# A change to a kernel

A Trainium2 kernel in raw Bass. Each change is traced through the code before it is run; then its result is given, and at the end why.

## The inputs

From the reference program:

~~~python
kernel_name = 'mk_adaln_attn_ffn_d1_seqx_r4_95f5b3'
~~~

The reference program's inputs, by name, type and shape:

~~~text
x: float32 [64, 64, 256]
condB_deltat: float32 [64]
itok_B_0_2: int32 [64]
L0_cond_amplitudes: float32 [64]
L0_cond_frequencies: float32 [64]
L0_attn_W_qkv: float32 [768, 256]
L0_attn_W_o: float32 [256, 256]
L0_attn_log_gamma: float32 [16]
L0_cond2_W1: float32 [256, 64]
L0_cond2_b1: float32 [64]
L0_cond2_v: float32 [64]
L0_ffn_clip_x: float32 [1]
L0_ffn_clip_down: float32 [1]
L0_ffn_w_gate: float32 [704, 256]
L0_ffn_w_up: float32 [704, 256]
L0_ffn_w_down: float32 [256, 704]
~~~

## The kernel

This version passes the check below. Parts that the changes do not touch are left out, as marked.

~~~python
from contextlib import ExitStack
import numpy as np
import concourse.bass as bass
from concourse import mybir
ALU = mybir.AluOpType
ACT = mybir.ActivationFunctionType
AX = mybir.AxisListType
F32 = mybir.dt.float32
F32R = mybir.dt.float32r
BF16 = mybir.dt.bfloat16
I32 = mybir.dt.int32
I8 = mybir.dt.int8
P = 128
B, S, D = 64, 64, 256
NH, DK = 16, 16
NA = 64
NI = 704
TOK = B * S
DC = D // P
HC = NH // DC
QR = HC // 2
HW = D // 2
PP = 4
TG = PP * P
G = TOK // TG
NPAIR = TOK // P
IC = -(-NI // P)
LAST = IC - 1
IH = NI - LAST * P
TB = 1024
NB = TOK // TB
U = 2 * LAST + 1
V = LAST + 1
LENT, LENT_LAST = (3, 5), (3,)
DVE_FIRST = (1, 4)
QMAX = 127.0
LN_EPS = 1e-5
NEG = 1e30
TWO_PI = 2.0 * np.pi
# ... lines 40 to 42 left out
ROUND = 1.5 * 2.0**23
RSQRT_SEED = float(0x5F3759DF)
NEWTON = 3
def build(nc, x, x_t, deltat, kinds, amp, freq, w_qkv_t, w_o_t, log_gamma, w1, b1, v, clip_x, clip_down, w_gate, w_up, w_down, out):
# ... lines 47 to 49 left out
    cs_dram = nc.dram_tensor("cs_dram", [2, TOK], F32).ap()
    x1_dram = nc.dram_tensor("x1_dram", [D, TOK], F32).ap()
    x1_u = x1_dram.rearrange("(c p) (n t) -> n p c t", p=P, t=512)
    with ExitStack() as ctx:
        def sb(name, shape, dt=F32):
            return ctx.enter_context(nc.sbuf_tensor(name, shape, dt))
        def sem(name):
            return ctx.enter_context(nc.semaphore(name))
        psum = ctx.enter_context(nc.psum_tensor("psum", [P, 8 * 512], F32))
        bank = [psum[:, 512 * i:512 * i + 512] for i in range(8)]
        arena = sb("arena", [P, NB * U * 512])
        at = [0]
        def carve(n):
            at[0] += n
            return arena[:, at[0] - n:at[0]]
# ... lines 65 to 71 left out
        x1 = [carve(PP * D).rearrange("p (n d) -> p n d", n=PP) for _ in range(2)]
# ... lines 73 to 76 left out
        pn, pT = (carve(PP * S).rearrange("p (q j) -> p q j", q=2) for _ in range(2))
# ... lines 78 to 83 left out
        def span(v):
            return 1024 if v < LAST else 512
        def hid_step(n, v):
            return arena[:, bass.ds(512 * (U * n + 2 * v), span(v))]
# ... lines 88 to 91 left out
        def raw(rows, cols, dt=F32):
            n = rows * cols * (1 if dt == I8 else 4) // 4
            at_raw[0] += n
            return pooled[:, at_raw[0] - n:at_raw[0]].bitcast(dt).rearrange("p (r d) -> p r d", r=rows)
# ... lines 96 to 119 left out
        gT = [sb(f"guT{i}", [P, DC, NI], BF16) for i in range(2)]
        gT5 = [sb(f"guT5{i}", [P, DC, 2, P], BF16) for i in range(2)]
# ... lines 122 to 124 left out
        identb = sb("identb", [P, P], BF16)
# ... lines 126 to 155 left out
        gu_ints = [early_ints[:, i * IC * D:(i + 1) * IC * D].rearrange("p (r d) -> p r d", r=IC) for i in range(2)]
# ... lines 157 to 173 left out
        xl_ok, yl_ok, wl_ok = sem("xl_ok"), sem("yl_ok"), sem("wl_ok")
# ... lines 175 to 186 left out
        s_mm, dec_done, y_mm, yT_ok, o_mm, x1_done = (sem(n) for n in ("s_mm", "dec_done", "y_mm", "yT_ok", "o_mm", "x1_done"))
        x1T_tr, x1T0_ok, x1T1_ok, w1_mm, tanh_ok, sv_mm = (sem(n) for n in ("x1T_tr", "x1T0_ok", "x1T1_ok", "w1_mm", "tanh_ok", "sv_mm"))
        rs_ok, tables_ok = sem("rs_ok"), sem("tables_ok")
        s_sub, ex_ok, p_ok, p_tr, pT_ok, pl_mm, pl_cp, pl_ok = (sem(n) for n in ("s_sub", "ex_ok", "p_ok", "p_tr", "pT_ok", "pl_mm", "pl_cp", "pl_ok"))
        gu_int, gu_tr, gu_ok, d_int, d_tr, dT_ok = (
            sem(n) for n in ("gu_int", "gu_tr", "gu_ok", "d_int", "d_tr", "dT_ok"))
# ... lines 193 to 199 left out
        TRIG, SMALL = 16 * 3, 16 * 8
        S_BANK = [4, 5, 6, 7]
        NS = DC * QR
        Y_BANK = [[bank[4], bank[5]], [bank[6], bank[7]]]
        K_BANK, Q_BANK, V_BANK = bank[0:2], bank[2:4], bank[0:2]
        scratch = bank[0].rearrange("q (i k) -> q i k", k=PP * NH)
        def o_bank(g, h):
            return bank[(1 if g < G - 1 else 2) + h]
        def x1T_bank(c):
            return bank[2:4] if c < G - 1 else bank[0:2]
        def pT_bank(c):
            return bank[2] if c < G - 2 else bank[3]
        def w1_bank(c):
            return bank[3] if c < G - 1 else bank[2]
        def sv_bank(c):
            return bank[2] if c < G - 1 else bank[3]
        def pool_bank(c):
            return bank[0:2] if c < G - 1 else bank[4:6]
        def pool_rows(y, c):
            return y[:, :, TG * c:TG * c + TG].rearrange("q k (p b j) -> q b k p j", b=2, j=S)
        def y_psum(b, half):
            return Y_BANK[half][b][:, 0:D].rearrange("q (c n t) -> q c n t", c=DC, n=2)
        def y_part(y, b, half):
            return y[:, :, :].rearrange("q c (n b t) -> q b c n t", n=PP, b=2)[:, b, :, 2 * half:2 * half + 2, :]
        def gate_bank(v):
            return psum[:, 2048 * (v % 2):2048 * (v % 2) + span(v)]
        def up_bank(v):
            return psum[:, 2048 * (v % 2) + 1024:2048 * (v % 2) + 1024 + span(v)]
        def is_lent(v, last):
            return v in (LENT_LAST if last else LENT)
        def own(n, v, last):
            return (V - len(LENT)) * n + sum(not is_lent(w, last) for w in range(v)) + 1
        def lent(n, v, last):
            return len(LENT) * n + sum(is_lent(w, last) for w in range(v)) + 1
        def made(engine, n, v, last):
            if is_lent(v, last):
                engine.wait_ge(hl_ok, lent(n, v, last))
            else:
                engine.wait_ge(h_ok, own(n, v, last))
        def before(n, v, last):
            return (n, v - 2, last) if v >= 2 else (n - 1, v + V - 2, False)
        @block.sync
        def _(sp):
# ... lines 243 to 251 left out
            for i, w in enumerate((w_gate, w_up)):
                sp.dma_start(raw_gu[i][:, 0:LAST, :], w[0:LAST * P, :].rearrange("(i p) d -> p i d", p=P)).then_inc(ld_gu[i], 16)
                for b in range(2):
                    sp.dma_start(raw_gu[i][IH * b:IH * b + IH, LAST, :], w[LAST * P:NI, :]).then_inc(ld_gu[i], 16)
            sp.dma_start(raw_d, w_down.rearrange("(c p) i -> p c i", p=P)).then_inc(ld_d, 16)
            sp.dma_start(clip[:, 0:1], clip_x.partition_broadcast(P)).then_inc(ld_small, 16)
# ... lines 258 to 263 left out
            sp.dma_start(xres[:, :, :], x_g[0]).then_inc(xres_in, 16)
            def rows(g):
                sp.wait_ge(rot_done, g)
                sp.dma_start(xinT, xt_g[g]).then_inc(xin_in, 16)
            def cosines(g):
                for k in range(2):
                    sp.dma_start(cs_rows[:, k, :], cs_dram[k, bass.ds(TG * g, TG)].partition_broadcast(P)).then_inc(cs_in, 16)
            def residuals(g):
                sp.wait_ge(x1_done, 2 * g)
                sp.dma_start(xres[:, :, :], x_g[g]).then_inc(xres_in, 16)
            def store_x1(c):
                sp.wait_ge(x1T0_ok, c + 1)
                sp.wait_ge(x1T1_ok, c + 1)
                sp.dma_start(x1_u[c], x1T[:, :, :]).then_inc(x1_out, 16)
# ... lines 278 to 308 left out
            def link(ins):
                count[0] += 1
                ins.then_inc(pool_c, 1)
                pool.wait_ge(pool_c, count[0])
# ... lines 313 to 350 left out
            def low_x(g):
                for k in range(DC):
                    pool.wait_ge(xT_ok, DC * g + k + 1)
                    pool.tensor_tensor(xT_lo[:, k, :], xrotT[:, k, :], xT[:, k, :].bitcast(F32), ALU.subtract).then_inc(xl_ok, 1)
            def allowed(c):
                def by_kind(k):
                    return kind[:, k, PP * c:PP * c + PP].unsqueeze(2).to_broadcast([P, PP, S])
                def cols(k):
                    return base[:, k, :].unsqueeze(1).to_broadcast([P, PP, S])
# ... lines 360 to 398 left out
            def multiply(n, last):
                for v in range(V):
                    if is_lent(v, last):
                        pool.wait_ge(up_ok, lent(n, v, last))
                        pool.tensor_tensor(hid_step(n, v), up[:, 0:span(v)], silu_2[:, v % 2, 0:span(v)], ALU.mult).then_inc(hl_ok, 1)
# ... lines 404 to 407 left out
        def _(act):
# ... lines 409 to 420 left out
            def link(ins):
                count[0] += 1
                ins.then_inc(act_c, 1)
                act.wait_ge(act_c, count[0])
            def integers(raw, ints_8, ints, inv, signal):
                for r in range(raw.shape[1]):
                    ins = act.activation(ints_8[:, r, :], raw[:, r, :], ACT.Identity, scale=inv[:, r:r + 1])
                link(ins)
                act.activation(ints, ints_8, ACT.Copy).then_inc(signal, 1)
            def up_weights(c):
                act.wait_ge(gu_tr, DC + c + 1)
                o = bank[6 + c][:, :].bitcast(BF16)
                act.activation(gT[1][:, c, :], o[:, 0:NI], ACT.Copy).then_inc(gu_ok, 1)
                for b in range(2):
                    act.activation(gT5[1][:, c, b, IH * b:IH * b + IH], o[:, LAST * P:NI], ACT.Copy).then_inc(gu_ok, 1)
            def down_weights(part):
                if part == 0:
                    act.wait_ge(d_tr, 1)
                    act.activation(dT[:, 0:4, :], bank[0][:, :].bitcast(BF16), ACT.Copy).then_inc(dT_ok, 1)
                    return
                last_rows = bank[1][:, :].bitcast(BF16)
                act.activation(dT[:, 4, :], last_rows[:, 0:D], ACT.Copy).then_inc(dT_ok, 1)
                for b in range(2):
                    half = slice(IH * b, IH * b + IH)
                    act.activation(dT[half, LAST + b, :], last_rows[half, D:2 * D], ACT.Copy).then_inc(dT_ok, 1)
            def k_copies(g, k):
                act.wait_ge(k_mm, DC * g + k + 1)
                act.activation(ksq[:, k, :], K_BANK[k][:, :], ACT.Square).then_inc(ksq_ok, 1)
                act.activation(kT[:, k, :], K_BANK[k][:, :], ACT.Copy).then_inc(kT_ok, 1)
            def q_copies(g, c):
                act.wait_ge(q_mm, DC * g + c + 1)
                for odd in range(2):
                    act.activation(qblk[:, c, odd, :], Q_BANK[c][:, :], ACT.Identity, scale=pmask[:, odd:odd + 1]).then_inc(q_ok, 1)
            def y_copy(g, half):
                act.wait_ge(y_mm, 2 * g + half + 1)
                for b in range(2):
                    act.activation(y_part(yT, b, half), y_psum(b, half), ACT.Copy).then_inc(yT_ok, 1)
            def next_x(g):
                act.wait_ge(rot_done, g + 1)
                act.wait_ge(v_mm, 2 * g)
                for k in range(DC):
                    act.activation(xT[:, k, :], xrotT[:, k, :], ACT.Copy).then_inc(xT_ok, 1)
            def x1_columns(c, k):
                act.wait_ge(x1T_tr, DC * c + k + 1)
                act.wait_ge(x1_out, 16 * c)
                act.activation(x1T[:, k, :], x1T_bank(c)[k][:, :], ACT.Copy).then_inc((x1T0_ok, x1T1_ok)[k], 1)
            def weights_t(c):
                act.wait_ge(p_tr, c + 1)
                act.activation(pT[:, :, :].rearrange("p q j -> p (q j)"), pT_bank(c)[:, 0:PP * S], ACT.Copy).then_inc(pT_ok, 1)
            def hidden_tanh(c):
                act.wait_ge(w1_mm, c + 1)
                act.activation(tanhT, w1_bank(c)[:, 0:TG // 2], ACT.Tanh, bias=b1_col[:, 0:1]).then_inc(tanh_ok, 1)
            def exponents(c):
                act.wait_ge(s_sub, c + 1)
                act.activation(ex[:, :, :], sm[:, :, :], ACT.Exp).then_inc(ex_ok, 1)
            def pooled_rows(c):
                act.wait_ge(pl_mm, c + 1)
                for b in range(2):
                    if c == G - 1:
                        act.wait_ge(pl_ok, G - 1 + b + 1)
                    act.activation(pool_rows(pooledT, c)[:, b], pool_bank(c)[b].rearrange("q (k p j) -> q k p j", k=DC, j=S),
                                   ACT.Copy).then_inc(pl_cp, 1)
            act.wait_ge(consts, 1)
            act.wait_ge(pmask_ok, 1)
            for k in range(DC):
                act.wait_ge(xT_tr, k + 1)
# ... lines 487 to 496 left out
            for g in range(G):
# ... lines 498 to 521 left out
                if g + 1 < G:
                    k_copies(g + 1, 1)
                    q_copies(g + 1, 0)
                y_copy(g, 1)
                if g == G - 1:
                    weights_t(c)
                    pooled_rows(c)
                if g + 1 < G:
                    q_copies(g + 1, 1)
                if g == 0:
                    act.wait_ge(d_sc_ok, 1)
                    integers(raw_d, d_8, d_ints[:, :, :], d_amax[:, 1, :], d_int)
                if g == 1:
                    act.wait_ge(g_sc_ok[0], 1)
                    integers(raw_gu[0], gu_8[0], gu_ints[0], g_inv[:, 0, :], gu_int)
            x1_columns(G - 1, 0)
            up_weights(0)
            hidden_tanh(G - 1)
            up_weights(1)
            exponents(G - 1)
            down_weights(0)
            weights_t(G - 1)
            down_weights(1)
            act.activation(table[:, :], f_col[:, :], ACT.Silu)
            pooled_rows(G - 1)
            def round_rows(i, k):
                act.activation(q8[:, k, :].rearrange("p (c t) -> p c t", c=DC), pooledT[:, :, bass.ds(512 * i, 512)],
                               ACT.Identity, scale=x_sc[:, 4:5]).then_inc(q8_ok, 1)
            def widen_rows(i, k):
                act.wait_ge(q8_ok, i)
                act.activation(xq[:, :, bass.ds(512 * i, 512)], q8[:, k, :].rearrange("p (c t) -> p c t", c=DC),
                               ACT.Copy).then_inc(xq_ok, 1)
            act.wait_ge(xs_ok, 1)
            round_rows(1, 1)
            widen_rows(1, 1)
            def gates(n, first, last):
                for v in range(V):
                    act.wait_ge(g_mm, V * n + v + 1)
# ... lines 560 to 592 left out
        def _(pe):
            pe.wait_ge(consts, 1)
            def parts(o, n, hi, lo, w_hi, w_lo, low_ready, signal, stationary_w):
                def mm(w, x, k, start=False, stop=False):
                    return pe.matmul(o, w(k), x(k), start=start, stop=stop) if stationary_w else pe.matmul(o, x(k), w(k), start=start, stop=stop)
                for k in range(n):
                    mm(w_hi, hi, k, start=(k == 0))
                    mm(w_lo, hi, k)
                low_ready()
                for k in range(n):
                    last = mm(w_hi, lo, k, stop=(k == n - 1))
                if signal is not None:
                    last.then_inc(signal, 1)
            def scores(g, c):
# ... lines 607 to 609 left out
                for p in range(PP):
                    for b in range(2):
                        t = p * P + b * S
                        for r in range(QR):
# ... lines 614 to 618 left out
                            if p == PP - 1 and b == 1:
                                mm.then_inc(s_mm, 1)
            def values(g, half, i, c):
                if i == 0 and c == 0:
                    pe.wait_ge(v_ok, PP * g + 2 * half + 2)
                    pe.wait_ge(dec_done, NS * g + NS)
                p = 2 * half + i
                at_y = (c * 2 + i) * S
                for odd in range(2):
                    for b in range(2):
                        rows = slice(S * b, S * b + S)
                        for r in range(QR):
                            at_v = (c * QR + r) * 64 + odd * 32
                            last = pe.matmul(Y_BANK[half][b][32 * r:32 * r + 32, at_y:at_y + S], vpad[rows, p, at_v:at_v + 32],
                                             dec[rows, c, r, p, odd * S:odd * S + S], start=(odd == 0), stop=(odd == 1))
                if i == 1 and c == DC - 1:
                    last.then_inc(y_mm, 1)
            def project(g, p):
                pe.wait_ge(yT_ok, 4 * g + 2 * (p // 2) + 2)
                if p == 0 and g < G - 1:
                    pe.wait_ge(kT_ok, DC * (g + 1) + DC)
                elif p == 0:
                    pe.wait_ge(s_sub, g)
                if p == 2 and g < G - 1:
                    pe.wait_ge(q_ok, 2 * DC * (g + 1) + 2)
                tokens = slice(p * P, p * P + P)
                parts(o_bank(g, p // 2)[:, (p % 2) * D:(p % 2) * D + D], DC, lambda c: yT[:, c, tokens], lambda c: yT_lo[:, c, tokens],
                      lambda c: woT[:, c, :], lambda c: woT_lo[:, c, :], lambda: pe.wait_ge(yl_ok, 4 * g + 2 * (p // 2) + 2), o_mm if p % 2 else None, False)
            def pool_tokens(c):
                pe.wait_ge(pT_ok, c + 1)
                for k in range(DC):
                    for p in range(PP):
                        for b in range(2):
                            rows = slice(S * b, S * b + S)
                            at_p = k * TG // 2 + p * S
                            last = pe.matmul(pool_bank(c)[b][:, at_p:at_p + S], x1[c % 2][rows, p, k * P:k * P + P],
                                             pT[rows, p // 2, (p % 2) * S:(p % 2) * S + S], start=True, stop=True)
                last.then_inc(pl_mm, 1)
            def x1_rows(c):
                pe.wait_ge(x1_done, 2 * c + 2)
                if c == G - 1:
                    pe.wait_ge(pl_cp, 2 * (G - 1))
                for k in range(DC):
                    for p in range(PP):
                        last = pe.transpose(x1T_bank(c)[k][:, p * P:p * P + P], x1[c % 2][:, p, k * P:k * P + P], ident[:, :])
                    last.then_inc(x1T_tr, 1)
            def weights_turn(c):
                pe.wait_ge(p_ok, c + 1)
                if c < G - 2:
                    pe.wait_ge(x1T0_ok, c + 2)
                for q in range(2):
                    last = pe.transpose(pT_bank(c)[:, q * P:q * P + P], pn[:, q, :], ident[:, :])
                last.then_inc(p_tr, 1)
            def hidden_layer(c):
                pe.wait_ge(ld_small, SMALL)
                pe.wait_ge(x1T0_ok, c + 1)
                pe.wait_ge(x1T1_ok, c + 1)
                for k in range(DC):
                    for h in range(2):
                        last = pe.matmul(w1_bank(c)[NA * h:NA * h + NA, 0:TG // 2], w1_sb[:, k, :], x1T[:, k, TG // 2 * h:TG // 2 * (h + 1)],
                                         start=(k == 0), stop=(k == DC - 1))
                last.then_inc(w1_mm, 1)
            def score_rows(c):
                pe.wait_ge(v_rep_ok, 2)
                pe.wait_ge(tanh_ok, c + 1)
                for q in range(2):
                    for e in range(2):
                        last = pe.matmul(sv_bank(c)[S * e:S * e + S, q * P:q * P + P], v_rep[:, q, :],
                                         tanhT[:, e * P:e * P + P], start=True, stop=True)
                last.then_inc(sv_mm, 1)
            def keep_clock(times, o, w, rows):
                for _ in range(times):
                    pe.matmul(o, w[:, :], rows, start=True, stop=True)
            def gate_up_weights():
                pe.wait_ge(yl_ok, 4 * G)
                for i in range(2):
                    pe.wait_ge(gu_int, 2)
                    for c in range(DC):
                        o = bank[4 + 2 * i + c][:, :].bitcast(BF16)
                        for k in range(IC):
                            n = P if k < LAST else IH
                            last = pe.transpose(o[:, k * P:k * P + n], gu_ints[i][0:n, k, c * P:c * P + P], identb[0:n, 0:n])
                        last.then_inc(gu_tr, 1)
            def down_weights():
                pe.wait_ge(d_int, 1)
                for k in range(IC):
                    n = P if k < LAST else IH
                    o = bank[0 if k < 4 else 1][:, :].bitcast(BF16)
                    for c in range(DC):
                        a = (k % 4) * D + c * P
                        last = pe.transpose(o[0:n, a:a + P], d_ints[:, c, k * P:k * P + n], identb[:, :])
                        if k == LAST:
                            last = pe.transpose(o[IH:2 * IH, a:a + P], d_ints[:, c, k * P:k * P + n], identb[:, :])
                last.then_inc(d_tr, 1)
            def project_x(g, o, s, j, signal):
                cols = slice(j * P, j * P + P)
                parts(o[j][:, :], DC, lambda k: xT[:, k, :], lambda k: xT_lo[:, k, :], lambda k: wT[:, s, k, cols],
                      lambda k: wT_lo[:, s, k, cols], lambda: pe.wait_ge(xl_ok, DC * g + DC), signal, True)
            def project_half(g, o, s, j, step, signal):
                cols = slice(j * P, j * P + P)
                if step == 0:
                    pe.matmul(o[j][:, :], wT[:, s, 0, cols], xT[:, 0, :], start=True, stop=False)
                    pe.matmul(o[j][:, :], wT_lo[:, s, 0, cols], xT[:, 0, :], start=False, stop=False)
                    pe.matmul(o[j][:, :], wT[:, s, 1, cols], xT[:, 1, :], start=False, stop=False)
                else:
                    pe.matmul(o[j][:, :], wT_lo[:, s, 1, cols], xT[:, 1, :], start=False, stop=False)
                    pe.wait_ge(xl_ok, DC * g + DC)
                    pe.matmul(o[j][:, :], wT[:, s, 0, cols], xT_lo[:, 0, :], start=False, stop=False)
                    pe.matmul(o[j][:, :], wT[:, s, 1, cols], xT_lo[:, 1, :], start=False, stop=True).then_inc(signal, 1)
            def squares(g, k, half=None):
                if half != 1:
                    pe.wait_ge(ksq_ok, DC * g + k + 1)
                    if k == 0:
                        pe.wait_ge(kT_ok, DC * g + 1)
                for p in range(PP) if half is None else range(2 * half, 2 * half + 2):
                    last = pe.matmul(scratch[:, 0, p * NH + k * HC:p * NH + k * HC + HC], ksq[:, k, p * P:p * P + P], hmask[:, :],
                                     start=True, stop=True)
                if k == DC - 1 and half != 0:
                    last.then_inc(var_mm, 1)
            def project_v(g):
                pe.wait_ge(rs_ok, g + 1)
                if g:
                    pe.wait_ge(x1_done, 2 * g - 1)
                for j in range(2):
                    for p in range(2 * j, 2 * j + 2):
                        tokens = slice(p * P, p * P + P)
                        parts(V_BANK[j][:, (p % 2) * D:(p % 2) * D + D], DC, lambda k: xT[:, k, tokens], lambda k: xT_lo[:, k, tokens],
                              lambda k: wT[:, 2, k, :], lambda k: wT_lo[:, 2, k, :], lambda: None,
                              v_mm if p % 2 else None, False)
# ... lines 748 to 765 left out
            for g in range(G):
# ... lines 767 to 783 left out
                if g + 1 < G:
                    values(g, 0, 0, 0)
                    pe.wait_ge(xT_ok, DC * (g + 1) + DC)
                    if g >= 2:
                        pe.wait_ge(pl_cp, 2 * c - 1)
                    project_half(g + 1, K_BANK, 1, 0, 0, k_mm)
                    values(g, 0, 0, 1)
                    project_half(g + 1, K_BANK, 1, 0, 1, k_mm)
                    values(g, 0, 1, 0)
                    if g >= 2:
                        pe.wait_ge(pl_cp, 2 * c)
                    project_half(g + 1, K_BANK, 1, 1, 0, k_mm)
                    values(g, 0, 1, 1)
                    project_half(g + 1, K_BANK, 1, 1, 1, k_mm)
                    values(g, 1, 0, 0)
                    if g:
                        pe.wait_ge(s_sub, g)
                    else:
                        pe.wait_ge(csT_ok, 1)
                    project_half(g + 1, Q_BANK, 0, 0, 0, q_mm)
                    values(g, 1, 0, 1)
                    project_half(g + 1, Q_BANK, 0, 0, 1, q_mm)
                    values(g, 1, 1, 0)
                    project_half(g + 1, Q_BANK, 0, 1, 0, q_mm)
                    values(g, 1, 1, 1)
                    squares(g + 1, 0, 0)
                    project_half(g + 1, Q_BANK, 0, 1, 1, q_mm)
                    squares(g + 1, 0, 1)
                    project(g, 0)
                    squares(g + 1, 1, 0)
                    project(g, 1)
                    squares(g + 1, 1, 1)
                    project(g, 2)
                    project(g, 3)
                else:
                    for half in range(2):
                        for i in range(2):
                            for k in range(DC):
                                values(g, half, i, k)
                    weights_turn(c)
                    pe.wait_ge(pl_cp, 2 * c)
                    pool_tokens(c)
                    for p in range(PP):
                        project(g, p)
            gate_up_weights()
            x1_rows(G - 1)
            hidden_layer(G - 1)
            down_weights()
            score_rows(G - 1)
            keep_clock(8, bank[2], identb, gu_ints[0][:, 0:2, :])
            weights_turn(G - 1)
            keep_clock(3, bank[2], identb, gu_ints[0][:, 0:2, :])
            pe.wait_ge(gu_ok, 12)
            pool_tokens(G - 1)
            def every_row(col, ready, done):
                pe.wait_ge(ready, 1)
                pe.transpose(bank[6][:, 0:P], col.to_broadcast([P, P]), ident[:, :]).then_inc(done, 1)
            pe.wait_ge(gu_ok, 12)
            keep_clock(3, bank[7], identb, gT[0][:, 0, 0:512])
            every_row(x_sc[:, 0:1], xm_ok, xm_all)
            keep_clock(10, bank[7], identb, gT[0][:, 0, 0:512])
            def products(n, first, last):
                for v in range(V):
                    for i, done in ((0, g_mm), (1, u_mm)):
                        o = gate_bank(v) if i == 0 else up_bank(v)
                        if first and v == 0 and i == 0:
                            pe.wait_ge(pl_cp, 2 * G)
                            pe.wait_ge(gu_ok, 12)
                            pe.wait_ge(xq0_ok, 1)
                        elif v == 0 and i == 0:
                            pe.wait_ge(xq_ok, 2 * n + 1)
                        if not (first and v < 2):
                            m, w, in_last = before(n, v, last)
                            if i == 0:
                                pe.wait_ge(silu_ok, V * m + w + 1)
                            elif is_lent(w, in_last):
                                pe.wait_ge(up_ok, lent(m, w, in_last))
                            else:
                                pe.wait_ge(h_ok, own(m, w, in_last))
                        if v < LAST:
                            for half in range(2):
                                if first and v == 0 and i == 0 and half == 1:
                                    pe.wait_ge(xq_ok, 1)
                                for c in range(DC):
                                    mm = pe.matmul(o[:, 512 * half:512 * half + 512], gT[i][:, c, v * P:v * P + P],
                                                   xq[:, c, bass.ds(TB * n + 512 * half, 512)], start=(c == 0), stop=(c == DC - 1))
                        else:
                            for m in range(2 * DC):
                                c, b = m // 2, m % 2
                                mm = pe.matmul(o[:, :], gT5[i][:, c, b, :], xq[:, c, bass.ds(TB * n + 512 * b, 512)],
                                               start=(m == 0), stop=(m == 2 * DC - 1))
                        mm.then_inc(done, 1)
            products(0, True, False)
            with pe.Fori(1, NB - 1) as n:
                products(n, False, False)
            products(NB - 1, False, True)
            def down(n):
                for v in range(V):
                    pe.wait_ge(hq_ok, V * n + v + 1)
                    for half in range(2):
                        u, w = (2 * v + half, v) if v < LAST else (U - 1, LAST + half)
                        for c in range(DC):
                            if v == 0 and n >= 2:
                                pe.wait_ge(fin_ok, 4 * (n - 2) + 2 * half + c + 1)
                            mm = pe.matmul(bank[4 * (n % 2) + 2 * half + c][:, :], dT[:, w, c * P:c * P + P], hid_q[:, U * n + u, 0:512],
                                           start=(v == 0), stop=(v == LAST))
                            if v == LAST:
                                mm.then_inc(d_mm, 1)
            pe.wait_ge(h_ok, own(NB - 1, V - 1, True))
            pe.wait_ge(up_ok, lent(NB - 1, LENT_LAST[-1], True))
            pe.wait_ge(silu_ok, V * NB)
            pe.wait_ge(dT_ok, 4)
            every_row(h_sc[:, 0:1], hm_ok, hm_all)
            for n in range(NB):
                down(n)
        @block.vector
        def _(dve):
            count = [0]
            def link(ins):
                count[0] += 1
                ins.then_inc(dve_c, 1)
                dve.wait_ge(dve_c, count[0])
            dve.memset(v_rep[:, :, :], 0.0).then_inc(dve_c, 1)
            for i in range(2):
                dve.memset(gT5[i][:, :, :, :], 0.0).then_inc(dve_c, 1)
            dve.memset(dT[:, LAST:IC + 1, :], 0.0).then_inc(dve_c, 1)
            count[0] += 4
            dve.wait_ge(ld_lg, 16)
# ... lines 912 to 947 left out
            dve.tensor_tensor(xrot[:, :, 0:HW], rot[:, 0, :, :], rot[:, 1, :, :], ALU.subtract).then_inc(rot_left, 1)
            dve.tensor_tensor(x1[0][:, :, HW:D], right, cos, ALU.mult).then_inc(dve_c, 1)
            count[0] += 2
            dve.wait_ge(dve_c, count[0])
            dve.tensor_tensor(xrot[:, :, HW:D], x1[0][:, :, 0:HW], x1[0][:, :, HW:D], ALU.add).then_inc(rot_done, 1)
            def low_weights(i, w, hi, lo):
                dve.wait_ge(w_ok, i + 1)
                dve.tensor_tensor(lo, w, hi.bitcast(F32), ALU.subtract).then_inc(wl_ok, 1)
# ... lines 956 to 964 left out
                dve.wait_ge(xT_ok, k + 1)
                dve.tensor_tensor(xT_lo[:, k, :], bank[k][:, :], xT[:, k, :].bitcast(F32), ALU.subtract).then_inc(xl_ok, 1)
            link(dve.tensor_tensor(heads, raw_heads, mean[:, :, :].unsqueeze(3).to_broadcast([P, DC, NH, DK]), ALU.subtract))
            dve.tensor_copy(wT[:, 1, :, :], centred).then_inc(wk_ok, 1)
            dve.wait_ge(wk_ok, 1)
            dve.tensor_tensor(wT_lo[:, 1, :, :], centred, wT[:, 1, :, :].bitcast(F32), ALU.subtract).then_inc(wk_ok, 1)
            def gate_weights():
                for c in range(DC):
                    dve.wait_ge(gu_tr, c + 1)
                    o = bank[4 + c][:, :].bitcast(BF16)
                    dve.tensor_copy(gT[0][:, c, :], o[:, 0:NI]).then_inc(gu_ok, 1)
                    for b in range(2):
                        dve.tensor_copy(gT5[0][:, c, b, IH * b:IH * b + IH], o[:, LAST * P:NI]).then_inc(gu_ok, 1)
            low_weights(1, raw_qkv[:, :, 2 * D:3 * D], wT[:, 2, :, :], wT_lo[:, 2, :, :])
            low_weights(2, raw_o, woT[:, :, :], woT_lo[:, :, :])
            def scales(raw, amax, inv, signal):
                link(dve.tensor_reduce(amax, raw, AX.X, ALU.max, apply_absolute_value=True))
                link(dve.tensor_scalar(amax, amax, 1.0 / QMAX, None, ALU.mult))
                dve.reciprocal(inv, amax).then_inc(signal, 1)
            def gu_scales(i):
                dve.wait_ge(ld_gu[i], 16 * 3)
                scales(raw_gu[i], g_sc[:, i, :], g_inv[:, i, :], g_sc_ok[i])
            def down_scales():
                dve.wait_ge(ld_d, 16)
                scales(raw_d, d_amax[:, 0, :], d_amax[:, 1, :], d_sc_ok)
            gu_scales(1)
            def decays(g, c):
                for r in range(QR):
                    dve.wait_ge(s_mm, NS * g + QR * c + r + 1)
                    h = c * HC + 2 * r
                    two_heads = decay[:, h:h + 2, :].rearrange("p h t -> p (h t)").unsqueeze(1).to_broadcast([P, PP, P])
                    dve.tensor_tensor(dec[:, c, r, :, :], bank[S_BANK[r]].rearrange("q (n k) -> q n k", n=PP), two_heads,
                                      ALU.mult).then_inc(dec_done, 1)
            def residual(g, h):
                dve.wait_ge(o_mm, 2 * g + h + 1)
                if h == 0:
                    dve.wait_ge(xres_in, 16 * g + 16)
                two = slice(2 * h, 2 * h + 2)
                dve.tensor_tensor(x1[g % 2][:, two, :], o_bank(g, h).rearrange("q (p d) -> q p d", p=2), xres[:, two, :],
                                  ALU.add).then_inc(x1_done, 1)
            def low_y(g, half):
                for b in range(2):
                    dve.wait_ge(yT_ok, 4 * g + 2 * half + b + 1)
                    dve.tensor_tensor(y_part(yT_lo, b, half), y_psum(b, half), y_part(yT, b, half).bitcast(F32), ALU.subtract).then_inc(yl_ok, 1)
            def kind_flags():
                dve.wait_ge(ld_small, SMALL)
# ... lines 1011 to 1024 left out
            def pooling_setup():
                for h in range(2):
                    rows = slice(NA * h, NA * h + NA)
                    dve.tensor_scalar(v_rep[rows, h, :], ones[rows, 0:S], v_col[rows, 0:1], None, ALU.mult).then_inc(v_rep_ok, 1)
                dve.tensor_copy(identb[:, :], ident[:, :]).then_inc(dve_c, 1)
                count[0] += 1
            N_LINKS = 2 + 3 * NEWTON
            C_LINKS = 5
            def newton(g):
                done = [0]
                def step(ins):
                    done[0] += 1
                    ins.then_inc(attn_c, 1)
                    dve.wait_ge(attn_c, N_LINKS * g + done[0])
                dve.wait_ge(var_mm, g + 1)
                sums, ve, t, seed = (scratch[:, i, :] for i in range(4))
                y = rs[:, :]
                step(dve.tensor_scalar(ve, sums, 1.0 / DK, LN_EPS, ALU.mult, ALU.add))
                step(dve.tensor_scalar(seed.bitcast(I32), ve.bitcast(I32), 1, None, ALU.logical_shift_right))
                step(dve.tensor_scalar(y.bitcast(I32), seed.bitcast(I32), -1.0, RSQRT_SEED, ALU.mult, ALU.add))
                for n in range(NEWTON):
                    step(dve.tensor_tensor(t, ve, y, ALU.mult))
                    step(dve.scalar_tensor_tensor(t, t, -0.5, y, ALU.mult, ALU.mult))
                    last = dve.scalar_tensor_tensor(y, t, 1.5, y, ALU.add, ALU.mult)
                    if n < NEWTON - 1:
                        step(last)
                last.then_inc(rs_ok, 1)
                assert done[0] == N_LINKS
            def scale_v(g, p):
                dve.wait_ge(rs_ok, g + 1)
                dve.wait_ge(v_mm, 2 * g + p // 2 + 1)
                rows = V_BANK[p // 2][:, (p % 2) * D:(p % 2) * D + D].rearrange("q (n o d) -> q n o d", o=2, d=DK)
                slots = vpad[:, p, :].rearrange("q (n s d) -> q n s d", s=4, d=DK)[:, :, 0:4:3, :]
                norm = rs[:, p * NH:p * NH + NH].rearrange("q (n o) -> q n o", o=2).unsqueeze(3).to_broadcast([P, NH // 2, 2, DK])
                dve.tensor_tensor(slots, rows, norm, ALU.mult).then_inc(v_ok, 1)
            def cstep(c, i, ins):
                ins.then_inc(cond_c, 1)
                dve.wait_ge(cond_c, C_LINKS * c + i)
            def softmax_scores(c):
                dve.wait_ge(sv_mm, c + 1)
                dve.wait_ge(masks_on, c + 1)
                cstep(c, 1, dve.tensor_tensor(sm[:, :, :], sv_bank(c)[:, 0:PP * S].rearrange("p (n l) -> p n l", l=S), mask, ALU.add))
                cstep(c, 2, dve.tensor_reduce(sm_c[:, 0, :], sm[:, :, :], AX.X, ALU.max))
                dve.tensor_tensor(sm[:, :, :], sm[:, :, :], sm_c[:, 0, :].unsqueeze(2).to_broadcast([P, PP, S]),
                                  ALU.subtract).then_inc(s_sub, 1)
            def softmax_weights(c):
                dve.wait_ge(ex_ok, c + 1)
                cstep(c, 3, dve.tensor_reduce(sm_c[:, 1, :], ex[:, :, :], AX.X, ALU.add))
                cstep(c, 4, dve.tensor_tensor(sm_c[:, 2, :], sm_c[:, 1, :], cnt[:, PP * c:PP * c + PP], ALU.mult))
                cstep(c, 5, dve.reciprocal(sm_c[:, 3, :], sm_c[:, 2, :]))
                if c:
                    dve.wait_ge(p_tr, c)
                dve.tensor_tensor(pn[:, :, :].rearrange("p q (b l) -> p (q b) l", l=S), ex[:, :, :],
                                  sm_c[:, 3, :].unsqueeze(2).to_broadcast([P, PP, S]), ALU.mult).then_inc(p_ok, 1)
            def largest_rows(c):
                dve.wait_ge(pl_cp, 2 * c + 2)
                dve.tensor_reduce(p_max[:, c:c + 1], pooledT[:, :, TG * c:TG * c + TG], AX.XY, ALU.max,
                                  apply_absolute_value=True).then_inc(pl_ok, 1)
            newton(0)
            for g in range(G):
# ... lines 1085 to 1106 left out
                    gu_scales(0)
                    dve.wait_ge(lg_exp, 2)
                    link(dve.tensor_scalar(clip_s[:, 1, :], clip_s[:, 0, :], 1.0, QMAX, ALU.add, ALU.mult))
                    link(dve.reciprocal(clip_s[:, 2, :], clip_s[:, 1, :]))
                if g + 1 < G:
                    newton(g + 1)
                else:
                    largest_rows(c)
                residual(g, 0)
                residual(g, 1)
            c = G - 1
            dve.wait_ge(x1T_tr, DC * c + DC)
            dve.wait_ge(x1_out, 16 * c)
            dve.tensor_copy(x1T[:, 1, :], x1T_bank(c)[1][:, :]).then_inc(x1T1_ok, 1)
            gate_weights()
            softmax_scores(c)
            softmax_weights(c)
            dve.wait_ge(pl_mm, G)
            for b in range(2):
                dve.tensor_reduce(p_max[:, c + b:c + b + 1], pool_bank(c)[b][:, :], AX.X, ALU.max,
                                  apply_absolute_value=True).then_inc(pl_ok, 1)
            dve.wait_ge(pl_ok, G + 1)
            dve.tensor_reduce(x_sc[:, 0:1], p_max[:, 0:G + 1], AX.X, ALU.max).then_inc(xm_ok, 1)
            dve.wait_ge(xm_all, 1)
            link(dve.tensor_reduce(x_sc[:, 1:2], bank[6][:, 0:P], AX.X, ALU.max))
            link(dve.tensor_tensor(x_sc[:, 3:4], x_sc[:, 1:2], clip_s[:, 2, 0:1], ALU.mult))
# ... lines 1133 to 1138 left out
            def largest(n, v, last):
                made(dve, n, v, last)
                dve.tensor_reduce(h_max[:, bass.ds(n, 1), v:v + 1], hid_step(n, v), AX.X, ALU.max,
                                  apply_absolute_value=True).then_inc(hm_done, 1)
            def hidden(n, last):
                for v in range(V):
                    if not is_lent(v, last):
                        dve.wait_ge(silu_ok, V * n + v + 1)
                        dve.wait_ge(u_mm, V * n + v + 1)
                        dve.tensor_tensor(hid_step(n, v), up_bank(v), silu_2[:, v % 2, 0:span(v)], ALU.mult).then_inc(h_ok, 1)
                    for w in (v - 2, v - 1):
                        if w >= 0 and w == v - (2 if is_lent(w, last) else 1):
                            largest(n, w, last)
                largest(n, V - 1, last)
# ... lines 1153 to 1164 left out
            def squeeze(v):
                dve.tensor_scalar(h8_flat[:, 1024 * v:1024 * v + span(v)], hid_step(0, v), k_col[:, v:v + 1], None, ALU.mult).then_inc(h80_ok, 1)
            def widen(n, v):
                m = span(v) // 512
                if n == 0 and v in DVE_FIRST:
                    dve.wait_ge(h80_ok, DVE_FIRST.index(v) + 1)
                else:
                    dve.wait_ge(h8_ok, V * n + v + 1 - sum(w < v or n > 0 for w in DVE_FIRST))
                dve.tensor_copy(hid_q[:, U * n + 2 * v:U * n + 2 * v + m, 0:512], h8[:, 2 * v:2 * v + m, :]).then_inc(hq_ok, 1)
            def finish(n, i):
                half, c = i // DC, i % DC
                tile = pooledT[:, c, 1024 * n + 512 * half:1024 * n + 512 * half + 512]
                dve.wait_ge(d_mm, 4 * n + i + 1)
                dve.wait_ge(x1_in_ok[2 * n + half], 16)
                dve.scalar_tensor_tensor(tile, bank[4 * (n % 2) + i][:, :], d_col[:, c:c + 1], tile, ALU.mult, ALU.add).then_inc(fin_ok, 1)
# ... lines 1180 to 1194 left out
_INS = {"x": "x", "x_t": "x", "deltat": "condB_deltat", "kinds": "itok_B_0_2", "amp": "L0_cond_amplitudes", "freq": "L0_cond_frequencies",
# ... lines 1196 to 1198 left out
def kernel(**inputs):
# ... lines 1200 to 1205 left out
    for arg, name in _INS.items():
# ... lines 1207 to 1209 left out
        args[arg] = nc.dram_tensor(f"in_{arg}", a.shape, _mybir.dt.from_np(a.dtype), kind="ExternalInput").ap()
    args["out"] = nc.dram_tensor("out_0", (D, TOK), F32, kind="ExternalOutput").ap()
# ... lines 1212 to 1215 left out
~~~

## The check

Each version is built for the chip and then run in the instruction-level simulator with its race detector on. The run must end, and the outputs must be finite and agree with the reference within bounds. A version can fail by a data race, a semaphore race, a deadlock, NaN or inf, wrong values, a read of memory that it has not written, or a refusal by the build. The simulator fills memory that was never written with NaN and refuses most reads of bytes that still belong to an earlier tile.

## Change 1, to the kernel above

~~~diff
--- before.py
+++ after.py
@@ -206,7 +206,7 @@
         def o_bank(g, h):
             return bank[(1 if g < G - 1 else 2) + h]
         def x1T_bank(c):
-            return bank[2:4] if c < G - 1 else bank[0:2]
+            return bank[2:4] if c < G - 1 else bank[4:6]
         def pT_bank(c):
             return bank[2] if c < G - 2 else bank[3]
         def w1_bank(c):
@@ -214,7 +214,7 @@
         def sv_bank(c):
             return bank[2] if c < G - 1 else bank[3]
         def pool_bank(c):
-            return bank[0:2] if c < G - 1 else bank[4:6]
+            return bank[0:2]
         def pool_rows(y, c):
             return y[:, :, TG * c:TG * c + TG].rearrange("q k (p b j) -> q b k p j", b=2, j=S)
         def y_psum(b, half):
@@ -428,7 +428,7 @@
                 link(ins)
                 act.activation(ints, ints_8, ACT.Copy).then_inc(signal, 1)
             def up_weights(c):
-                act.wait_ge(gu_tr, DC + c + 1)
+                act.wait_ge(gu_tr, c + 1)
                 o = bank[6 + c][:, :].bitcast(BF16)
                 act.activation(gT[1][:, c, :], o[:, 0:NI], ACT.Copy).then_inc(gu_ok, 1)
                 for b in range(2):
@@ -477,6 +477,7 @@
                 act.wait_ge(pl_mm, c + 1)
                 for b in range(2):
                     if c == G - 1:
+                        act.wait_ge(pl_mm, G + b)
                         act.wait_ge(pl_ok, G - 1 + b + 1)
                     act.activation(pool_rows(pooledT, c)[:, b], pool_bank(c)[b].rearrange("q (k p j) -> q k p j", k=DC, j=S),
                                    ACT.Copy).then_inc(pl_cp, 1)
@@ -525,7 +526,8 @@
                 y_copy(g, 1)
                 if g == G - 1:
                     weights_t(c)
-                    pooled_rows(c)
+                    down_weights(0)
+                    down_weights(1)
                 if g + 1 < G:
                     q_copies(g + 1, 1)
                 if g == 0:
@@ -539,9 +541,8 @@
             hidden_tanh(G - 1)
             up_weights(1)
             exponents(G - 1)
-            down_weights(0)
+            pooled_rows(G - 2)
             weights_t(G - 1)
-            down_weights(1)
             act.activation(table[:, :], f_col[:, :], ACT.Silu)
             pooled_rows(G - 1)
             def round_rows(i, k):
@@ -641,23 +642,32 @@
                     pe.wait_ge(s_sub, g)
                 if p == 2 and g < G - 1:
                     pe.wait_ge(q_ok, 2 * DC * (g + 1) + 2)
+                elif p == 2:
+                    pe.wait_ge(pT_ok, g)
                 tokens = slice(p * P, p * P + P)
                 parts(o_bank(g, p // 2)[:, (p % 2) * D:(p % 2) * D + D], DC, lambda c: yT[:, c, tokens], lambda c: yT_lo[:, c, tokens],
                       lambda c: woT[:, c, :], lambda c: woT_lo[:, c, :], lambda: pe.wait_ge(yl_ok, 4 * g + 2 * (p // 2) + 2), o_mm if p % 2 else None, False)
             def pool_tokens(c):
                 pe.wait_ge(pT_ok, c + 1)
-                for k in range(DC):
-                    for p in range(PP):
-                        for b in range(2):
-                            rows = slice(S * b, S * b + S)
-                            at_p = k * TG // 2 + p * S
-                            last = pe.matmul(pool_bank(c)[b][:, at_p:at_p + S], x1[c % 2][rows, p, k * P:k * P + P],
-                                             pT[rows, p // 2, (p % 2) * S:(p % 2) * S + S], start=True, stop=True)
-                last.then_inc(pl_mm, 1)
+                def mm(k, p, b):
+                    rows = slice(S * b, S * b + S)
+                    at_p = k * TG // 2 + p * S
+                    return pe.matmul(pool_bank(c)[b][:, at_p:at_p + S], x1[c % 2][rows, p, k * P:k * P + P],
+                                     pT[rows, p // 2, (p % 2) * S:(p % 2) * S + S], start=True, stop=True)
+                if c < G - 1:
+                    for k in range(DC):
+                        for p in range(PP):
+                            for b in range(2):
+                                last = mm(k, p, b)
+                    last.then_inc(pl_mm, 1)
+                    return
+                for b in range(2):
+                    for k in range(DC):
+                        for p in range(PP):
+                            last = mm(k, p, b)
+                    last.then_inc(pl_mm, 1)
             def x1_rows(c):
                 pe.wait_ge(x1_done, 2 * c + 2)
-                if c == G - 1:
-                    pe.wait_ge(pl_cp, 2 * (G - 1))
                 for k in range(DC):
                     for p in range(PP):
                         last = pe.transpose(x1T_bank(c)[k][:, p * P:p * P + P], x1[c % 2][:, p, k * P:k * P + P], ident[:, :])
@@ -689,19 +699,14 @@
             def keep_clock(times, o, w, rows):
                 for _ in range(times):
                     pe.matmul(o, w[:, :], rows, start=True, stop=True)
-            def gate_up_weights():
-                pe.wait_ge(yl_ok, 4 * G)
-                for i in range(2):
-                    pe.wait_ge(gu_int, 2)
-                    for c in range(DC):
-                        o = bank[4 + 2 * i + c][:, :].bitcast(BF16)
-                        for k in range(IC):
-                            n = P if k < LAST else IH
-                            last = pe.transpose(o[:, k * P:k * P + n], gu_ints[i][0:n, k, c * P:c * P + P], identb[0:n, 0:n])
-                        last.then_inc(gu_tr, 1)
-            def down_weights():
-                pe.wait_ge(d_int, 1)
+            def gate_up_weights(i, c):
+                o = bank[4 + 2 * i + c][:, :].bitcast(BF16)
                 for k in range(IC):
+                    n = P if k < LAST else IH
+                    last = pe.transpose(o[:, k * P:k * P + n], gu_ints[i][0:n, k, c * P:c * P + P], identb[0:n, 0:n])
+                last.then_inc(gu_tr, 1)
+            def down_weights(first):
+                for k in range(first, first + 2):
                     n = P if k < LAST else IH
                     o = bank[0 if k < 4 else 1][:, :].bitcast(BF16)
                     for c in range(DC):
@@ -709,7 +714,8 @@
                         last = pe.transpose(o[0:n, a:a + P], d_ints[:, c, k * P:k * P + n], identb[:, :])
                         if k == LAST:
                             last = pe.transpose(o[IH:2 * IH, a:a + P], d_ints[:, c, k * P:k * P + n], identb[:, :])
-                last.then_inc(d_tr, 1)
+                if first + 2 == IC:
+                    last.then_inc(d_tr, 1)
             def project_x(g, o, s, j, signal):
                 cols = slice(j * P, j * P + P)
                 parts(o[j][:, :], DC, lambda k: xT[:, k, :], lambda k: xT_lo[:, k, :], lambda k: wT[:, s, k, cols],
@@ -801,47 +807,54 @@
                     else:
                         pe.wait_ge(csT_ok, 1)
                     project_half(g + 1, Q_BANK, 0, 0, 0, q_mm)
+                    squares(g + 1, 0, 0)
                     values(g, 1, 0, 1)
                     project_half(g + 1, Q_BANK, 0, 0, 1, q_mm)
+                    squares(g + 1, 0, 1)
                     values(g, 1, 1, 0)
                     project_half(g + 1, Q_BANK, 0, 1, 0, q_mm)
+                    squares(g + 1, 1, 0)
                     values(g, 1, 1, 1)
-                    squares(g + 1, 0, 0)
                     project_half(g + 1, Q_BANK, 0, 1, 1, q_mm)
-                    squares(g + 1, 0, 1)
-                    project(g, 0)
-                    squares(g + 1, 1, 0)
-                    project(g, 1)
                     squares(g + 1, 1, 1)
-                    project(g, 2)
-                    project(g, 3)
+                    for p in range(PP):
+                        project(g, p)
                 else:
                     for half in range(2):
                         for i in range(2):
                             for k in range(DC):
                                 values(g, half, i, k)
+                            if half == 0 and i == 0:
+                                pe.wait_ge(d_int, 1)
+                                pe.wait_ge(pl_cp, 2 * c)
+                            if half == 0 or i == 0:
+                                down_weights(2 * (2 * half + i))
                     weights_turn(c)
-                    pe.wait_ge(pl_cp, 2 * c)
-                    pool_tokens(c)
                     for p in range(PP):
                         project(g, p)
-            gate_up_weights()
+            pe.wait_ge(yl_ok, 4 * G)
+            pe.wait_ge(gu_int, 2)
+            for c in range(DC):
+                gate_up_weights(1, c)
             x1_rows(G - 1)
+            keep_clock(3, bank[2], identb, gu_ints[0][:, 0:2, :])
             hidden_layer(G - 1)
-            down_weights()
+            gate_up_weights(0, 0)
             score_rows(G - 1)
-            keep_clock(8, bank[2], identb, gu_ints[0][:, 0:2, :])
+            gate_up_weights(0, 1)
+            pe.wait_ge(dT_ok, 4)
+            pool_tokens(G - 2)
             weights_turn(G - 1)
             keep_clock(3, bank[2], identb, gu_ints[0][:, 0:2, :])
-            pe.wait_ge(gu_ok, 12)
+            pe.wait_ge(pl_cp, 2 * (G - 1))
             pool_tokens(G - 1)
             def every_row(col, ready, done):
                 pe.wait_ge(ready, 1)
                 pe.transpose(bank[6][:, 0:P], col.to_broadcast([P, P]), ident[:, :]).then_inc(done, 1)
             pe.wait_ge(gu_ok, 12)
-            keep_clock(3, bank[7], identb, gT[0][:, 0, 0:512])
+            keep_clock(5, bank[7], identb, gT[0][:, 0, 0:512])
             every_row(x_sc[:, 0:1], xm_ok, xm_all)
-            keep_clock(10, bank[7], identb, gT[0][:, 0, 0:512])
+            keep_clock(6, bank[7], identb, gT[0][:, 0, 0:512])
             def products(n, first, last):
                 for v in range(V):
                     for i, done in ((0, g_mm), (1, u_mm)):
@@ -968,13 +981,12 @@
             dve.tensor_copy(wT[:, 1, :, :], centred).then_inc(wk_ok, 1)
             dve.wait_ge(wk_ok, 1)
             dve.tensor_tensor(wT_lo[:, 1, :, :], centred, wT[:, 1, :, :].bitcast(F32), ALU.subtract).then_inc(wk_ok, 1)
-            def gate_weights():
-                for c in range(DC):
-                    dve.wait_ge(gu_tr, c + 1)
-                    o = bank[4 + c][:, :].bitcast(BF16)
-                    dve.tensor_copy(gT[0][:, c, :], o[:, 0:NI]).then_inc(gu_ok, 1)
-                    for b in range(2):
-                        dve.tensor_copy(gT5[0][:, c, b, IH * b:IH * b + IH], o[:, LAST * P:NI]).then_inc(gu_ok, 1)
+            def gate_weights(c):
+                dve.wait_ge(gu_tr, DC + c + 1)
+                o = bank[4 + c][:, :].bitcast(BF16)
+                dve.tensor_copy(gT[0][:, c, :], o[:, 0:NI]).then_inc(gu_ok, 1)
+                for b in range(2):
+                    dve.tensor_copy(gT5[0][:, c, b, IH * b:IH * b + IH], o[:, LAST * P:NI]).then_inc(gu_ok, 1)
             low_weights(1, raw_qkv[:, :, 2 * D:3 * D], wT[:, 2, :, :], wT_lo[:, 2, :, :])
             low_weights(2, raw_o, woT[:, :, :], woT_lo[:, :, :])
             def scales(raw, amax, inv, signal):
@@ -1110,19 +1122,19 @@
                     link(dve.reciprocal(clip_s[:, 2, :], clip_s[:, 1, :]))
                 if g + 1 < G:
                     newton(g + 1)
-                else:
-                    largest_rows(c)
                 residual(g, 0)
                 residual(g, 1)
             c = G - 1
             dve.wait_ge(x1T_tr, DC * c + DC)
             dve.wait_ge(x1_out, 16 * c)
             dve.tensor_copy(x1T[:, 1, :], x1T_bank(c)[1][:, :]).then_inc(x1T1_ok, 1)
-            gate_weights()
+            gate_weights(0)
             softmax_scores(c)
+            gate_weights(1)
             softmax_weights(c)
-            dve.wait_ge(pl_mm, G)
+            largest_rows(c - 1)
             for b in range(2):
+                dve.wait_ge(pl_mm, G + b)
                 dve.tensor_reduce(p_max[:, c + b:c + b + 1], pool_bank(c)[b][:, :], AX.X, ALU.max,
                                   apply_absolute_value=True).then_inc(pl_ok, 1)
             dve.wait_ge(pl_ok, G + 1)
~~~

### Trace

**Step 1. Hunks, in order.** G = 8, PP = 4, DC = 2, IC = 6, LAST = 5, IH = 64; the printed uses fit c = g-1 inside the loop.
- `x1T_bank(7)` goes from banks 0,1 to 4,5. `pool_bank(7)` goes from banks 4,5 to 0,1.
- `up_weights(c)` waits for `gu_tr` c+1, not DC+c+1.
- `pooled_rows(7)` gains `pl_mm >= G + b`.
- ACT at g=7: `pooled_rows(6)` leaves, both `down_weights` parts enter. In the tail, `pooled_rows(6)` takes their place.
- `project(7, 2)` gains `pT_ok >= 7`.
- `pool_tokens(7)` runs b outermost with two `pl_mm` increments. `x1_rows` loses its `pl_cp` wait.
- `gate_up_weights(i, c)` and `down_weights(first)` are split, and `d_tr` fires at first = 4.
- `squares` moves into the Q projection. At g=7 the down transposes sit between values. The PE tail is reordered, with new `keep_clock` counts.
- DVE: `gate_weights(c)` waits DC+c+1; `largest_rows(6)` moves to the tail; a `pl_mm` wait is added per b.
- Partly left out: ACT, PE and DVE loop heads for each g, the declarations of dT and d_ints, and Pool's `allowed`.

**Step 2. Do banks 0,1 come free for the down transposes at g=7?** The calls are first = 0 after (half 0, i 0), 2 after (0,1), 4 after (1,0). Rows k=0..3 go to bank 0, k=4,5 to bank 1.
- Bank 0 held V tokens 0,1. `values` waits `v_ok >= 4*7+2 = 30`, so `scale_v` p=0,1 has read it. Scratch in bank 0 was last read by `newton(7)`, whose last instruction raises `rs_ok`.
- Bank 1 is written only after half 1's `v_ok >= 32`.
- `pl_cp >= 12` covers `pooled_rows(0..5)`.

d_ints is covered by `d_int >= 1`. identb is written by DVE in `pooling_setup`. Where that is called is left out, but later DVE links wait on `dve_c`, and `v_ok` at g=7 follows them in DVE order. Closed.

**Step 3. ACT's copies to dT.** `d_tr` becomes 1 on the last transpose of first = 4 (4+2 = 6 = IC). The Trainium skill's TensorE page says matmuls complete in program order, so the earlier transposes are done too. Part 0 gives `dT_ok` 1; part 1 gives 2, 3, 4. `pe.wait_ge(dT_ok, 4)` stands before `pool_tokens(G - 2)` writes banks 0,1. dT's zero rows are memset at the start and must survive until here, so its early fill meets storage already held. Its declaration is unseen; no printed line makes it shared.

**Step 4. Does bank 3 clash at g=7?** `pT_bank(6)` is bank 3, and `o_bank(7, 1)` is bank 3. The former `pool_tokens(6)` wait on pT_ok ordered these and is gone from here. `elif p == 2: pe.wait_ge(pT_ok, g)` asks 7, which `weights_t(6)` supplies. ACT reaches that copy after `y_copy(7,1)`, whose `y_mm` = 16 PE has already raised. Projections p=0,1 use bank 2, guarded by `s_sub >= 7`.

**Step 5. Moved squares, g = 0, 3, 6.** `squares(g+1, 0, 0)` writes bank 0 columns 0..63, where K_BANK[0] was.
- It waits for `ksq_ok` 2(g+1)+1 and `kT_ok` 2(g+1)+1, so both ACT reads are over. For g=0 that is 3 and 3; for g=6, 15 and 15.
- `squares(g+1, 1, 0)` waits for `ksq_ok` 2(g+1)+2 and runs before `values(g,1,1,1)`. Could ACT be stuck behind `y_copy(g,1)`? The printed order is `k_copies(g + 1, 1)`, `q_copies(g + 1, 0)`, `y_copy(g, 1)`, and `k_mm` was raised earlier.
- ACT work before that is partly hidden; y_copy(g,0) would need only `y_mm` 2g+1, already issued by PE.

The interleaved Q accumulation is in banks 2,3 and values in 4..7, so a start flag in bank 0 does not clear their bits: the skill's PSUM page confines that clear to its own bank.

**Step 6. Banks 4..7 in the tail.** `yl_ok >= 32` retires all Y reads, since `low_y` itself follows `yT_ok`.
- `gate_up_weights(1, c)` fills 6,7, giving `gu_tr` 1,2; ACT reads `bank[6 + c]` at c+1.
- `x1_rows(7)` fills 4,5 after `x1_done >= 16`.
- `gate_up_weights(0, 0)` overwrites bank 4 after `hidden_layer(7)` waited for `x1T0_ok` and `x1T1_ok` at 8, so both copies are done. The same covers bank 5.

`gu_tr` is then 3,4, matching DVE's DC+c+1. The numbering is consistent.

**Step 7. Banks 2,3 in the tail.** The new `keep_clock(3, bank[2], ...)` follows x1_done = 16, so `residual(7,0)` has read bank 2. `hidden_layer(7)` restarts bank 2 on the same engine. The second bank 2 keep_clock follows `tanh_ok >= 8`, waited in `score_rows`. Bank 3 takes scores; `weights_turn(7)` rewrites it after `p_ok >= 8`, past the DVE read. Its operands, identb and gu_ints[0], are written under `gu_int >= 2`.

**Step 8. Pool counts.**
- `pool_tokens(6)` raises `pl_mm` to 7; `pooled_rows(6)` raises `pl_cp` to 14. `largest_rows(c - 1)` is c=6 and waits for 14, raising `pl_ok` to 7.
- `pool_tokens(7)` waits for `pl_cp` 14 and `pT_ok` 8. `pl_mm` is 8 after bank 0 is full, 9 after bank 1.
- DVE reduces bank 0 at 8 while PE writes bank 1: different banks. ACT reads bank 0 at `pl_ok` 8 while DVE reads bank 1, then bank 1 at 9.

`dve.wait_ge(pl_ok, G + 1)` asks 9 = 7+2. Each bank gets one row half in this pass, so no two row tiles meet in a bank. x1[0] and x1[1] are not rewritten between residuals 6 and 7 and the pool matmuls that read them. pT: `weights_t(7)` needs `p_tr` 8, behind the `pool_tokens(6)` matmuls.

**Step 9. Is there a cycle in the tail?** One feasible order:
1. PE gate_up(1), x1_rows; ACT x1_columns and DVE x1T copy; hidden_layer, gate_up(0,0).
2. ACT up_weights(0), tanh; PE score_rows, gate_up(0,1), pool_tokens(6).
3. DVE gate_weights(0), softmax_scores, gate_weights(1); ACT up_weights(1), exponents, pooled_rows(6).
4. DVE softmax_weights, largest_rows(6); PE weights_turn(7); ACT weights_t(7); PE pool_tokens(7); DVE reduces; ACT pooled_rows(7).

Every wait is met by an earlier entry or by work before the tail.

**Step 10. Into the products.** `gate_bank(0)` is banks 0,1; `pl_cp >= 16` covers ACT's reads, themselves behind DVE's through `pl_ok`. `up_bank(0)` is banks 2,3, freed by pT_ok 8. Banks 4..7 follow `gu_ok >= 12` (6 from ACT, 6 from DVE). Bank 7's keep_clock also stands behind it, as does `every_row` in bank 6.

**Step 11. Forecast.** No fault is found. The riskiest new access is `pool_tokens(G - 2)` writing banks 0,1 after the down weights, closed by `pe.wait_ge(dT_ok, 4)`; next is bank 3 in `project(7, 2)`, closed by the new `pT_ok` wait. The remaining doubt lies in the unseen loop heads. A pass is expected.

Verdict before the run: it passes the check (chance of passing: 88 in 100).

### Result

The version passed the check. It also gave the right result on a Trainium2 chip.

## Why change 1 passed

A near version failed with a data race:

~~~text
PsumBankConflict: PSUM bank conflict (core 0): PE WRITE(psum) and the earlier Activation READ(psum) both use PSUM bank 3, partitions 0-31, and nothing orders them: the earlier instruction is Activation instruction #186 and engine PE is only synchronized with Activation instructions through #185.
Prior Instruction I-768 : ACT Activation wait:S[p_tr]>=7 out=[dt.float32@arena_set+16128:[[22528, 128], [1, 256]]] in=[dt.float32@psum_set+1536:[[4096, 128], [1, 256]], 0, 1, 0] func=ActivationFunctionType.Copy  update:S[pT_ok]++1
[cut]
~~~

From that version to this one:

~~~diff
--- before.py
+++ after.py
@@ -643,4 +643,6 @@
                 if p == 2 and g < G - 1:
                     pe.wait_ge(q_ok, 2 * DC * (g + 1) + 2)
+                elif p == 2:
+                    pe.wait_ge(pT_ok, g)
                 tokens = slice(p * P, p * P + P)
                 parts(o_bank(g, p // 2)[:, (p % 2) * D:(p % 2) * D + D], DC, lambda c: yT[:, c, tokens], lambda c: yT_lo[:, c, tokens],
@@ -836,5 +838,5 @@
                 gate_up_weights(1, c)
             x1_rows(G - 1)
-            keep_clock(3, bank[7], identb, gu_ints[0][:, 0:2, :])
+            keep_clock(3, bank[2], identb, gu_ints[0][:, 0:2, :])
             hidden_layer(G - 1)
             gate_up_weights(0, 0)
~~~

The easiest break is bank 3 at g = 7. `pT_bank(6)` returns `bank[3]`, where `weights_turn(6)` puts its transposes and `weights_t(6)` reads them on ACT. `o_bank(7, 1)` is `bank[2 + 1]`, so `project(7, 2)` writes that bank too. Before the change, `pool_tokens(c)` stood between them and its `pe.wait_ge(pT_ok, c + 1)`, with c = 6, ordered them. The change moves that call to the tail. `elif p == 2: pe.wait_ge(pT_ok, g)` restores the order: 7 is reached only by `weights_t(6)`.

The near version lacks those two lines. The other line that differs moves a `keep_clock` from bank 7 to bank 2; neither is bank 3, so the message is not about it. Its message names an ACT read at `psum_set+1536`, which is 3 × 512, waiting `p_tr` >= 7 and raising `pT_ok`: that is `weights_t(6)`. The PE write is not named; likely it is the first matmul of `project(7, 2)`. PE was synchronized only through #185, likely the `y_copy(7, 1)` copy behind `yT_ok` 32, one instruction short of #186.

The rule comes from the message and the Trainium skill's PSUM page: two engines on one bank and quadrant need an order. By that page the overlap raises `PSUM_COLLISION` on the chip; the near version there is not run.

The trace in hindsight. The forecast was right. Step 4 decided it: it found the bank 3 overlap, saw that the moved `pool_tokens(6)` had supplied the order, and closed it with `pT_ok` 7. No conclusion is found false, but one detail is loose. In step 5, `squares(g+1, 0, 0)` writes only columns 0..7 and 16..23 of bank 0; the four calls together fill 0..63. The counts hold on recount: `pl_cp` 12, 14 and 16; `pl_mm` 7, 8 and 9; `pl_ok` 7, 8 and 9; `gu_ok` 6 + 6; `dT_ok` 4. Step 11 ranked the `dT_ok` wait above bank 3; the near version's run shows the bank 3 line to be needed, while dropping the `dT_ok` wait is not run. Step 2 (where `pooling_setup` is called), step 3 (dT's declaration) and step 5 (the ACT loop head) rested on left-out lines; the pass settles those doubts for the checker, and the right result on the chip agrees.

To carry over. When a call is moved later on one engine, list the semaphore waits inside it and check whether the instructions that now run earlier reuse a PSUM bank that one of those waits had protected.
